# A change to a kernel

A Trainium2 kernel in Tile. Each change is traced through the code before it is run; then its result is given, and at the end why.

## The inputs

From the reference program:

~~~python
kernel_name = 'mk_cond_resid_d2_seqx_r2_223f79'
~~~

The reference program's inputs, by name, type and shape:

~~~text
x: float32 [2, 2048, 512]
itok_B_0_2: int32 [2]
itok_B_0_63: int32 [2]
L0_cond_wi: float32 [5, 512, 2048]
L0_cond_wo: float32 [5, 2048, 512]
L0_cond_swi: float32 [2, 512, 2048]
L0_cond_swo: float32 [2, 2048, 512]
L0_cond_g1: float32 [1536, 512]
L0_cond_g2: float32 [512, 3]
L1_cond_W: float32 [64, 512, 512]
L1_cond_b: float32 [64, 512]
~~~

## The kernel

This version passes the check below.

~~~python
from contextlib import ExitStack
import concourse.bass as bass
import concourse.tile as tile
from concourse import mybir
from concourse.masks import make_identity
from concourse._compat import with_exitstack
F32 = mybir.dt.float32
AF = mybir.ActivationFunctionType
ALU = mybir.AluOpType
AX = mybir.AxisListType
PSUM = bass.MemoryType.PSUM
DRAM = bass.MemoryType.DRAM
P = 128
TB = 1024
TQ = 256
NP = 7
ADD, SUB = ALU.add, ALU.subtract
SLOT_A = {1: 0, 2: 2, 4: 3, 3: 4, 5: 5, 6: 6, 7: 7}
SLOT_B = {1: 0, 2: 2, 3: 3, 4: 4, 5: 5, 6: 6, 7: 7}
PART_B = {1: 0, 2: 1, 3: 2, 4: 3, 5: 4, 6: 5, 7: 6}
PLAIN_A = {0: 0, 2: 1, 3: 2}
@with_exitstack
def cond_resid_kernel(
    ctx: ExitStack,
    tc: tile.TileContext,
    x: bass.AP,
    type_label: bass.AP,
    cat_ids: bass.AP,
    wi: bass.AP,
    wo: bass.AP,
    swi: bass.AP,
    swo: bass.AP,
    g1: bass.AP,
    g2: bass.AP,
    W: bass.AP,
    bvec: bass.AP,
    out: bass.AP,
):
    nc = tc.nc
    B, S, D = x.shape
    E, _, F = wi.shape
    NCAT = W.shape[0]
    NX = g2.shape[1]
    DC = D // P
    NG = F // P // 4
    NBB = S // TB
    NB = B * NBB
    assert DC == 4 and NG == 4
    const = ctx.enter_context(tc.tile_pool(name="const", bufs=1))
    qp = ctx.enter_context(tc.tile_pool(name="q", bufs=4))
    xp = ctx.enter_context(tc.tile_pool(name="xr", bufs=3))
    wp = ctx.enter_context(tc.tile_pool(name="w", bufs=12))
    snp = ctx.enter_context(tc.tile_pool(name="sn", bufs=6))
    topp = ctx.enter_context(tc.tile_pool(name="top", bufs=6))
    yp = ctx.enter_context(tc.tile_pool(name="y", bufs=1))
    bigp = ctx.enter_context(tc.tile_pool(name="big", bufs=1))
    iop = ctx.enter_context(tc.tile_pool(name="io", bufs=2))
    small = ctx.enter_context(tc.tile_pool(name="small", bufs=1))
    ps = ctx.enter_context(tc.tile_pool(name="ps", bufs=2, space=PSUM))
    dram = ctx.enter_context(tc.tile_pool(name="dram", bufs=1, space=DRAM))
    label, cat = [], []
    def read_ids():
        ids = const.tile([1, 2, B], type_label.dtype, name="ids")
        nc.sync.dma_start(out=ids[:, 0, :], in_=type_label.rearrange("(o b) -> o b", o=1))
        nc.sync.dma_start(out=ids[:, 1, :], in_=cat_ids.rearrange("(o b) -> o b", o=1))
        for b in range(B):
            label.append(nc.sync.value_load(ids[0:1, 0, b : b + 1], min_val=0, max_val=E - 1))
        for b in range(B):
            cat.append(nc.sync.value_load(ids[0:1, 1, b : b + 1], min_val=0, max_val=NCAT - 1))
    ident = const.tile([P, P], F32, name="ident")
    make_identity(nc, ident)
    ones = const.tile([P, P], F32, name="ones")
    nc.vector.memset(ones, 1.0)
    wi_v = wi.rearrange("e (c p) (r f) -> p (e c) r f", p=P, r=4)
    swi_v = swi.rearrange("e (c p) (r f) -> p (e c) r f", p=P, r=4)
    wo_v = wo.rearrange("e (r g p) d -> p (e r) g d", p=P, g=NG)
    swo_v = swo.rearrange("e (r g p) d -> p (e r) g d", p=P, g=NG)
    W_v = W.rearrange("e (c p) d -> p (e c) d", p=P)
    g1_v = g1.rearrange("(k p) d -> p k d", p=P)
    NE = 2 + B
    units = [(e, blk) for e in range(2) for blk in range(NB)]
    units += [(2 + b, b * NBB + t) for b in range(B) for t in range(NBB)]
    ws = {
        (e, kind, part): dram.tile(
            [P, 12 if part == "o" else 16, 512], F32, name=f"ws_{e}_{kind}_{part}"
        )
        for e in range(NE)
        for kind in range(2)
        for part in "ost"
    }
    xr = {blk: dram.tile([P, 16, TQ], F32, name=f"xr_{blk}") for blk in range(NB)}
    xs = {blk: dram.tile([P, NP, NP, TQ], F32, name=f"xs_{blk}") for blk in range(NB)}
    ys = {
        (j, blk): dram.tile([P, DC, TB], F32, name=f"ys_{j}_{blk}")
        for j in range(NX)
        for blk in range(NB)
    }
    def sums_a(eng, pick, put):
        a11, a12, a21, a22 = pick(0, 0), pick(1, 0), pick(0, 1), pick(1, 1)
        for o, i0, i1, op in (
            (put(5), a21, a22, ADD),
            (put(7), a11, a21, SUB),
            (put(6), put(5), a11, SUB),
            (put(3), a12, put(6), SUB),
        ):
            eng.tensor_tensor(o, i0, i1, op)
            yield
    class Prep:
        def __init__(self, e, kind):
            self.e, self.kind = e, kind
            self.todo = list(range(NG))
            self.left = {part: NG for part in "ost"}
            self.p, self.late, self.reading, self.free, self.since = [], [], 0, 0, 0
        def begin(self):
            if not self.todo:
                return
            g = self.todo.pop(0)
            self.since = clock[0]
            e, kind = self.e, self.kind
            t = bigp.tile([P, 2048], F32, tag="raw", bufs=1, name=f"pr_{e}_{kind}_{g}")
            raw = t.rearrange("p (q b d f) -> p q b d f", q=4, b=2, d=2)
            cols = slice(g * P, (g + 1) * P)
            for c in range(DC):
                if kind == 0 and e < 2:
                    src = swi_v[:, e * DC + c, :, cols]
                elif kind == 0:
                    src = wi_v[:, bass.ds(label[e - 2] * DC + c, 1), :, cols]
                    src = src.rearrange("p o r f -> p (o r) f")
                elif e < 2:
                    src = swo_v[:, e * 4 + c, g, :].rearrange("p (r f) -> p r f", r=4)
                else:
                    src = wo_v[:, bass.ds(label[e - 2] * 4 + c, 1), g, :]
                    src = src.rearrange("p o (r f) -> p (o r) f", r=4)
                src = src.rearrange("p (c d) f -> p c d f", c=2)
                a, b = divmod(c, 2)
                for k, q in enumerate((1, 2) if a else (0, 3)):
                    nc.sync.dma_start(out=raw[:, q, b, :, :], in_=src[:, k, :, :])
            place = lambda n: SLOT_A[n] - 4
            quad = {(0, 0): 0, (1, 0): 1, (1, 1): 2, (0, 1): 3}
            own = {}
            def view(part):
                if part not in own:
                    self.flush(1 << 30, part)
                    own[part] = bigp.tile(
                        [P, 1536 if part == "o" else 2048], F32, tag=part, bufs=1,
                        name=f"p{part}_{e}_{kind}_{g}",
                    )
                form = {
                    "s": "p (s b d f) -> p s b d f",
                    "o": "p (q s f) -> p q s f",
                    "t": "p (n s f) -> p n s f",
                }[part]
                return own[part].rearrange(form, s=4, f=P, **({"b": 2} if part == "s" else {}))
            def line(part, pick, put):
                gen = sums_a(nc.gpsimd, pick, put)
                def op(k):
                    next(gen)
                    if part != "t":
                        self.reading -= 1
                        self.free = clock[0] + 3
                    if k == 3:
                        self.late.append((clock[0] + 3, part, g, own[part]))
                return [lambda k=k: op(k) for k in range(4)]
            self.p += line(
                "o", lambda r, c: raw[:, 0:3, r, c, :], lambda n: view("o")[:, :, place(n), :]
            )
            self.p += line(
                "s", lambda r, c: raw[:, quad[r, c]], lambda n: view("s")[:, place(n)]
            )
            self.p += line(
                "t", lambda r, c: view("s")[:, :, r, c], lambda n: view("t")[:, :, place(n)]
            )
            self.reading = 8
        def flush(self, now, only="ost"):
            for job in list(self.late):
                due, part, g, t = job
                if due > now or part not in only:
                    continue
                self.late.remove(job)
                nc.sync.dma_start(
                    out=ws[self.e, self.kind, part][:, :, g * P : (g + 1) * P],
                    in_=t.rearrange("p (n f) -> p n f", f=P),
                )
                self.left[part] -= 1
        def step(self):
            self.flush(clock[0])
            done = self.can()
            if done:
                self.p.pop(0)()
            self.more()
            return done
        def can(self):
            return bool(self.p) and (len(self.p) != 12 or clock[0] >= self.since + 6)
        def more(self):
            if self.reading == 0 and (not self.p or clock[0] >= self.free):
                self.begin()
        def over(self):
            return not (self.todo or self.p or self.late)
        def force(self, part):
            self.more()
            while self.left[part]:
                if self.p:
                    self.p.pop(0)()
                self.more()
                if not self.p:
                    self.flush(1 << 30)
    xraw = {}
    def new_x(n):
        t = [xp.tile([P, 2, 4, TQ], F32, tag="xr", name=f"x_{n}_{a}") for a in range(2)]
        xraw[n] = t
        return t
    def keep_x(n):
        v = xr[units[n][1]].rearrange("p (a c q) f -> p a c q f", a=2, c=2)
        for a in range(2):
            nc.sync.dma_start(out=v[:, a], in_=xraw[n][a])
    def place_x(n, k, pt):
        q, h = divmod(k, 2)
        for a in range(2):
            nc.scalar.activation(
                xraw[n][a][:, :, q, h * P : (h + 1) * P], pt[:, 2 * a : 2 * a + 2, :], AF.Copy
            )
    def load_x(n, lag):
        blk = units[n][1]
        b, t0 = divmod(blk, NBB)
        new_x(n)
        xn = {}
        def fetch(k):
            r0 = t0 * TB + k * P
            xn[k] = iop.tile([P, D], F32, tag="xn", name=f"xn_{blk}_{k}")
            nc.scalar.dma_start(out=xn[k], in_=x[b, r0 : r0 + P, :])
        fetch(0)
        fetch(1)
        for _ in range(lag):
            yield
        for k in range(TB // P):
            pt = ps.tile([P, DC, P], F32, tag="m", name=f"pt_{blk}_{k}")
            for c in range(DC):
                nc.tensor.transpose(pt[:, c, :], xn[k][:, c * P : (c + 1) * P], ident)
            place_x(n, k, pt)
            if k + 2 < TB // P:
                fetch(k + 2)
            yield
        keep_x(n)
    later = []
    def first_x():
        new_x(0)
        half = [
            bigp.tile([P, 4, D], F32, tag=tag, bufs=1, name=f"xn_0_{h}")
            for h, tag in enumerate(("raw", "s"))
        ]
        def load(h, engines):
            src = x[0, h * 512 : (h + 1) * 512, :].rearrange("(k p) d -> p k d", p=P)
            for k, eng in zip((0, 2), engines):
                eng.dma_start(out=half[h][:, k : k + 2, :], in_=src[:, k : k + 2, :])
        load(0, (nc.sync, nc.scalar))
        later.append(lambda: load(1, (nc.sync, nc.sync)))
        for k in range(TB // P):
            h, k4 = divmod(k, 4)
            pt = ps.tile([P, DC, P], F32, tag="m", name=f"pt_0_{k}")
            for c in range(DC):
                nc.tensor.transpose(pt[:, c, :], half[h][:, k4, c * P : (c + 1) * P], ident)
            place_x(0, k, pt)
            if k in (3, 5, 7):
                yield
        keep_x(0)
    x_ops = {}
    def fetch_parts(n, i):
        t = xp.tile([P, NP, TQ], F32, tag="xr", name=f"xs_{n}_{i}")
        nc.sync.dma_start(out=t, in_=xs[units[n][1]][:, i - 1])
        for k in PART_B:
            x_ops[n, i, k] = t[:, PART_B[k], :]
    def keep_parts(n, i):
        o = xs[units[n][1]][:, i - 1]
        quad, sums = parts_of[n, i]
        nc.sync.dma_start(out=o[:, 0, :], in_=quad[:, 0, 0, :])
        nc.sync.dma_start(out=o[:, 1:3, :], in_=quad[:, 1, :, :])
        nc.sync.dma_start(out=o[:, 3:7, :], in_=sums)
    parts_of = {}
    def x_sums(n):
        v = [t.rearrange("p b (c d) f -> p b c d f", c=2) for t in xraw[n]]
        b11, b12, b21, b22 = (v[r][:, :, c] for r in range(2) for c in range(2))
        new = lambda k: topp.tile([P, 4, TQ], F32, tag="top", name=f"x{k}_{n}")
        def outer(o, i0, i1):
            for b in range(2):
                nc.gpsimd.tensor_tensor(o[:, b], i0[:, b], i1[:, b], SUB)
                yield
        def inner(i, quad):
            t = new(f"i{i}")
            s = lambda k: t[:, SLOT_B[k] - 4, :]
            pk = lambda r, c: quad[:, r, c, :]
            for k, i0, i1 in (
                (5, pk(0, 1), pk(0, 0)),
                (6, pk(1, 1), s(5)),
                (7, pk(1, 1), pk(0, 1)),
                (4, pk(1, 0), s(6)),
            ):
                x_ops[n, i, k] = s(k)
                nc.gpsimd.tensor_tensor(s(k), i0, i1, SUB)
                yield
            for k, (r, c) in {1: (0, 0), 2: (1, 0), 3: (1, 1)}.items():
                x_ops[n, i, k] = quad[:, r, c, :]
            parts_of[n, i] = (quad, t)
        sq = lambda t: t.rearrange("p (b d) f -> p b d f", b=2)
        yield from inner(1, b11)
        yield "next"
        if n == 0:
            yield from inner(2, b21)
            yield "next"
        t1, t2 = sq(new("t1")), sq(new("t2"))
        yield from outer(t1, b12, b11)
        yield from outer(t2, b22, t1)
        yield from inner(6, t2)
        yield "next"
        if n:
            yield from inner(2, b21)
            yield "next"
        yield from inner(5, t1)
        yield from outer(b12, b22, b12)
        yield "next"
        yield from inner(7, b12)
        yield from outer(b21, b21, t2)
        yield "next"
        yield from inner(4, b21)
        yield "next"
        yield from inner(3, b22)
        yield "next"
    MAKES = range(NB)
    SEQ_UP = [
        ("x", 1, 0), ("x", 1, 1), ("y", 5, 0), ("y", 5, 1), ("x", 6, 0), ("x", 6, 1),
        ("z", 2, 0), ("x", 7, 0), ("x", 7, 1), ("z", 2, 1), ("x", 4, 0), ("x", 4, 1),
        ("y", 3, 0), ("y", 3, 1),
    ]
    I_UP = lambda n: [1, 6, 2, 5, 7, 4, 3] if n else [1, 2, 6, 5, 7, 4, 3]
    I_DN = [1, 2, 3, 7, 6, 5, 4]
    SNAP = {6: "b", 7: "c"}
    SLOTS_DN = []
    for j, i in enumerate(I_DN):
        head = ("z2", "x6", "y5", "x7")
        if j == 0:
            head = ("x1", "y5", "x6", "z2", "x7")
        elif j == NP - 1:
            head = ("x6", "y5", "x7", "z2")
        SLOTS_DN += [(i, name) for name in head]
        if j + 1 < NP:
            SLOTS_DN.append((I_DN[j + 1], "x1"))
        SLOTS_DN += [(i, "x4"), (i, "y3")]
    K_UP = list(dict.fromkeys(k for _, k, _ in SEQ_UP))
    w_order = []
    for n in range(len(units)):
        w_order += [(n, 0, i, k) for i in I_UP(n) for k in K_UP]
        w_order += [(n, 1, i, int(name[1])) for i, name in SLOTS_DN]
    w_tiles, w_next = {}, [0]
    last_use = {(kind, i): at for at, (n, kind, i, k) in enumerate(w_order) if n == 0}
    clock = [0]
    preps = {}
    def ready(e, kind, part, need):
        if (e, kind) not in preps:
            return e == 0
        prep = preps[e, kind]
        if prep.left[part] and need:
            while prep_bg[0] is not prep:
                for other in "ost":
                    prep_bg[0].force(other)
                prep_bg.pop(0)
            prep.force(part)
        return not prep.left[part]
    def fetch_w(upto):
        while w_next[0] < min(upto, len(w_order)):
            n, kind, i, k = w_order[w_next[0]]
            e = units[n][0]
            si, sk = SLOT_A[i], SLOT_A[k]
            part = ("t" if sk >= 4 else "s") if si >= 4 else "o" if sk >= 4 else None
            if n == 0 and not begin.may(kind, i, k, w_used[0]):
                return
            if part and not ready(e, kind, part, w_next[0] < w_used[0] + 2):
                return
            w_next[0] += 1
            if n == 0 and begin.take(kind, i, k):
                continue
            t = wp.tile([P, NG, P], F32, tag="w", name=f"w_{n}_{kind}_{i}_{k}")
            flat = t.rearrange("p g f -> p (g f)")
            if si >= 4 and sk >= 4:
                nc.sync.dma_start(out=flat, in_=ws[e, kind, "t"][:, (si - 4) * 4 + sk - 4, :])
            elif si >= 4:
                nc.sync.dma_start(out=flat, in_=ws[e, kind, "s"][:, (si - 4) * 4 + sk, :])
            elif sk >= 4:
                nc.sync.dma_start(out=flat, in_=ws[e, kind, "o"][:, PLAIN_A[si] * 4 + sk - 4, :])
            else:
                (a, c), (b, d) = divmod(si, 2), divmod(sk, 2)
                row, col = 2 * a + b, 2 * c + d
                if kind == 0 and e < 2:
                    nc.sync.dma_start(out=flat, in_=swi_v[:, e * DC + row, col, :])
                elif kind == 0:
                    src = wi_v[:, bass.ds(label[e - 2] * DC + row, 1), col, :]
                    nc.sync.dma_start(out=flat, in_=src.rearrange("p o f -> p (o f)"))
                elif e < 2:
                    nc.sync.dma_start(
                        out=t, in_=swo_v[:, e * 4 + row, :, col * P : (col + 1) * P]
                    )
                else:
                    src = wo_v[:, bass.ds(label[e - 2] * 4 + row, 1), :, col * P : (col + 1) * P]
                    nc.sync.dma_start(out=t, in_=src.rearrange("p o g f -> p (o g) f"))
            w_tiles[n, kind, i, k] = t
    class First:
        def __init__(self, y):
            qa = qp.tile([P, 4096], F32, tag="q", name="first_a")
            qs = qp.tile([P, 4096], F32, tag="q", name="first_s")
            yf = y.rearrange("p c q t -> p (c q t)")
            cut = lambda t, h: t[:, h * 2048 : (h + 1) * 2048].rearrange(
                "p (b d f) -> p b d f", b=2, d=2
            )
            self.q = {(0, 1): cut(qa, 0), (0, 2): cut(yf, 0), (0, 4): cut(yf, 1), (0, 0): cut(qa, 1)}
            self.space = {5: cut(qs, 0), 6: cut(qs, 1), 7: self.q[0, 0], 3: self.q[0, 2]}
            self.late = []
            self.made = {}
            self.ahead = self.outer2(2)
            for i, (a, c) in ((1, (0, 0)), (0, (0, 1)), (4, (1, 1)), (2, (1, 0))):
                if i == 2:
                    later.pop()()
                nc.sync.dma_start(
                    out=self.q[0, i], in_=swi_v[:, 2 * a : 2 * a + 2, 2 * c : 2 * c + 2, :]
                )
        def second(self):
            for i, (a, c), tag in ((1, (0, 0), "raw"), (2, (1, 0), "o"), (0, (0, 1), "s"), (4, (1, 1), "t")):
                t = bigp.tile([P, 2048], F32, tag=tag, bufs=1, name=f"second_{i}")
                v = t.rearrange("p (b g d f) -> p b d g f", b=2, g=NG, d=2)
                self.q[1, i] = v
                for b in range(2):
                    nc.sync.dma_start(
                        out=t[:, b * 1024 : (b + 1) * 1024].rearrange("p (g f) -> p g f", g=NG),
                        in_=swo_v[:, 2 * a + b, :, c * 256 : (c + 1) * 256],
                    )
            t = xp.tile([P, 2048], F32, tag="xr", name="second_5")
            self.space2 = t.rearrange("p (b g d f) -> p b d g f", b=2, g=NG, d=2)
        def flush(self, keep=0):
            while len(self.late) > keep:
                o, t = self.late.pop(0)
                nc.sync.dma_start(out=o, in_=t)
        def sum_of(self, eng, kind, i, o, x0, x1, op):
            for b, d in ((0, 0), (1, 0), (0, 1), (1, 1)) if kind else ((0, slice(0, 2)), (1, slice(0, 2))):
                eng.tensor_tensor(o[:, b, d], x0[:, b, d], x1[:, b, d], op)
                yield
            self.q[kind, i] = o
            si = (SLOT_A[i] - 4) * 4
            for b in range(2) if kind else ():
                for d in range(2):
                    to = ws[0, kind, "s"][:, si + 2 * b + d, :].rearrange("p (g f) -> p g f", g=NG)
                    self.late.append((to, o[:, b, d]))
            if not kind:
                self.late.append(
                    (ws[0, kind, "s"][:, si : si + 4, :], o.rearrange("p b d f -> p (b d) f"))
                )
        def outer(self, which):
            q = {i: v for (kind, i), v in self.q.items() if kind == 0}
            for i in which:
                x0, x1, op = {
                    5: (q[0], q[4], ADD),
                    6: (q.get(5), q[1], SUB),
                    7: (q[1], q[0], SUB),
                    3: (q[2], q.get(6), SUB),
                }[i]
                for _ in self.sum_of(nc.vector, 0, i, self.space[i], x0, x1, op):
                    pass
                q[i] = self.q[0, i]
        def outer2(self, i):
            q = lambda k: self.q[1, k]
            make = lambda *args: self.sum_of(nc.gpsimd, 1, *args)
            if i == 2:
                yield from make(5, self.space2, q(0), q(4), ADD)
                yield from make(6, q(0), q(5), q(1), SUB)
            elif i == 3:
                yield from make(3, q(1), q(2), q(6), SUB)
            elif i == 7:
                yield from make(7, q(2), q(4), q(6), SUB)
        def may(self, kind, i, k, used):
            after = {(1, 3, 1): 1, (1, 7, 1): 2}.get((kind, i, k))
            return after is None or used > last_use[1, after]
        def take(self, kind, i, k):
            if kind == 1 and (i, k) in ((3, 1), (7, 1)):
                for _ in self.outer2(i):
                    pass
            quad = self.q[kind, i]
            blk = {n: quad[:, r, c] for n, (r, c) in
                   {1: (0, 0), 2: (1, 0), 0: (0, 1), 4: (1, 1)}.items()}
            if not kind:
                blk = {n: v.rearrange("p (g f) -> p g f", g=NG) for n, v in blk.items()}
            if k in (1, 2, 4):
                if kind == 1 or i in (1, 2, 5, 6):
                    w_tiles[0, kind, i, k] = blk[k]
                    return True
                self.flush()
                return False
            if k == 6 and (kind, i, 5) not in self.made:
                self.make(kind, i, 5, blk)
            if (kind, i, k) not in self.made:
                self.make(kind, i, k, blk)
            w_tiles[0, kind, i, k] = self.made[kind, i, k]
            return True
        def make(self, kind, i, k, blk):
            t = wp.tile([P, NG, P], F32, tag="w", name=f"w_0_{kind}_{i}_{k}")
            self.made[kind, i, k] = t
            x0, x1, op = {
                5: lambda: (blk[0], blk[4], ADD),
                6: lambda: (self.made[kind, i, 5], blk[1], SUB),
                7: lambda: (blk[1], blk[0], SUB),
                3: lambda: (blk[2], self.made[kind, i, 6], SUB),
            }[k]()
            eng = nc.gpsimd if kind == 1 or i in (4, 3) else nc.vector
            eng.tensor_tensor(t, x0, x1, op)
            self.flush(3 if kind else 1)
            si, sk = SLOT_A[i], SLOT_A[k] - 4
            if si < 4:
                o = ws[0, kind, "o"][:, PLAIN_A[si] * 4 + sk, :]
            else:
                o = ws[0, kind, "t"][:, (si - 4) * 4 + sk, :]
            self.late.append((o, t.rearrange("p g f -> p (g f)")))
    w_used = [0]
    def used_w():
        w_used[0] += 1
        fetch_w(w_used[0] + 12)
    prep_bg, other_bg = [], []
    def step(bg):
        while bg:
            try:
                next(bg[0][1])
                return
            except StopIteration:
                bg.pop(0)
    def prep_step():
        done = prep_bg[0].step()
        if prep_bg[0].over():
            prep_bg.pop(0)
        return done
    pace = [0.0]
    def prep_paced(rate):
        clock[0] += 1
        if prep_bg:
            prep_bg[0].flush(clock[0])
        pace[0] = min(pace[0] + rate, 4.0) if prep_bg else 0.0
        while prep_bg and pace[0] >= 1 and prep_step():
            pace[0] -= 1
    PULSES = 64
    pulse = const.tile([1, PULSES], F32, name="pulse")
    seen = const.tile([1, 1], F32, name="seen")
    pulses, debt = [0], [0]
    def prep_run(count):
        if not prep_bg:
            return
        debt[0] = min(debt[0] + count, 4) if count else 0
        most = count + 1
        ready = False
        while prep_bg and debt[0] and most:
            if prep_bg[0].can() and not ready:
                k = pulses[0] % PULSES
                pulses[0] += 1
                mark = pulse[:, k : k + 1]
                nc.vector.memset(mark, 0.0)
                nc.gpsimd.tensor_tensor(seen, mark, mark, ADD)
                ready = True
            if not prep_step():
                break
            debt[0] -= 1
            most -= 1
    def advance(gen, count=None):
        while count is None or count > 0:
            mark = next(gen, "next")
            if mark:
                return True
            if count is not None:
                count -= 1
        return False
    INNER = {11: (0, 0), 12: (0, 1), 21: (1, 0), 22: (1, 1)}
    def qtile(n, name):
        return qp.tile([P, 4096], F32, tag="q", name=f"{name}_{n}")
    def blk_of(t, cc):
        r, q = INNER[cc]
        o = (r * 2 + q) * 1024
        return t[:, o : o + 1024].rearrange("p (g t) -> p g t", g=NG)
    def quad_of(y, q):
        m1, n1 = INNER[q]
        v = y[:, 2 * m1 : 2 * m1 + 2, 2 * n1 : 2 * n1 + 2, :]
        return v.rearrange("p m q t -> p m (q t)")
    def make_tops(n, H, i, quad, tops, y=None):
        def b(cc):
            v = blk_of(H[quad], cc)
            return v if y is None else v.rearrange("p (a b) t -> p a (b t)", a=2)
        def new(k):
            if y is None:
                t = topp.tile([P, NG, TQ], F32, tag="top", name=f"t_{n}_{i}_{k}")
                tops[i, k] = [t[:, g, :] for g in range(NG)]
                return t
            v = quad_of(y, {5: 21, 6: 12, 7: 22, 4: 11}[k])
            tops[i, k] = [v[:, g // 2, g % 2 * TQ : (g % 2 + 1) * TQ] for g in range(NG)]
            return v
        t1 = new(5)
        nc.vector.tensor_tensor(t1, b(12), b(11), SUB)
        yield
        t2 = new(6)
        nc.vector.tensor_tensor(t2, b(22), t1, SUB)
        yield
        nc.vector.tensor_tensor(new(7), b(22), b(12), SUB)
        yield
        nc.vector.tensor_tensor(new(4), b(21), t2, SUB)
        yield
    def up(n, xg, tops, y):
        O = {}
        plan = {
            1: ("store", 11, None),
            6: ("acc", 21, 11 if n else 21),
            2: ("acc", 11, 11),
            5: ("store", 22, None),
            7: ("acc", 21, 21),
            4: ("acc", 21, 21),
            3: ("acc", 12, 12),
        }
        final = {2: 11, 4: 21, 3: 12}
        tg = iter(())
        for j, i in enumerate(I_UP(n)):
            mode, dst, src = plan[i]
            store = mode == "store"
            if dst not in O:
                O[dst] = qtile(n, f"h{dst}")
            if i == 5:
                O[12] = qtile(n, "h12")
            if n == 0 and i == 1:
                O[21] = qtile(n, "h21")
            half = lambda q, cc, d: blk_of(O[q], cc)[:, 2 * d : 2 * d + 2, :]
            bank, sn, seed = {}, {}, {}
            def relu(q, cc):
                v = blk_of(O[q], cc)
                nc.scalar.activation(v, v, AF.Relu)
            def wide(q, cc):
                o = blk_of(O[q], cc)
                nc.vector.tensor_tensor(o, blk_of(O[22], cc), blk_of(O[21], cc), ADD)
                if q == 22:
                    relu(22, cc)
            wides = {
                5: {11: (12, 11), 12: (12, 22), 13: (12, 21)},
                7: {1: (12, 12), 11: (22, 11), 13: (22, 22)},
                4: {1: (22, 21), 11: (22, 12)},
            }.get(i, {})
            done = False
            if i == (5 if n else 3):
                tg = make_tops(n, O, 1, 11, tops, y)
            top_at = {5: (2, 5), 3: (1, 11)}.get(i, ()) if n else (1, 3, 11, 13)
            for s, (bk, k, d) in enumerate(SEQ_UP):
                first = (bk, k) in (("x", 1), ("y", 5))
                if first:
                    bank[bk, d] = ps.tile(
                        [P, 2, TQ], F32, tag=bk, name=f"u{bk}_{n}_{i}_{d}"
                    )
                p = bank[bk, d]
                wt = w_tiles[n, 0, i, k]
                for g in range(2):
                    nc.tensor.matmul(
                        p[:, g, :],
                        lhsT=wt[:, 2 * d + g, :],
                        rhs=x_ops[n, i, k],
                        start=first and g == 0,
                        stop=True,
                        skip_group_check=True,
                    )
                if all(kk != k for _, kk, _ in SEQ_UP[s + 1 :]):
                    used_w()
                if k == 1:
                    z = bank["z", d] = ps.tile(
                        [P, 2, TQ], F32, tag="z", name=f"uz_{n}_{i}_{d}"
                    )
                    if store:
                        nc.scalar.activation(z, p, AF.Copy)
                    else:
                        nc.vector.tensor_tensor(z, p, half(src, 11, d), ADD)
                elif bk == "x" and k in SNAP:
                    t = snp.tile([P, 2, TQ], F32, tag="sn", name=f"us_{n}_{i}_{k}_{d}")
                    if store:
                        nc.scalar.activation(t, p, AF.Copy)
                    else:
                        nc.vector.tensor_tensor(
                            t, p, half(src, 12 if k == 6 else 22, d), ADD
                        )
                    sn[SNAP[k], d] = t
                    if k == 7:
                        nc.vector.tensor_tensor(
                            half(dst, 22, d), bank["y", d], t, ADD
                        )
                        if d == 1 and i in final:
                            relu(dst, 22)
                elif bk == "z":
                    nc.scalar.activation(
                        half(dst, 11, d), p, AF.Relu if i in final else AF.Copy
                    )
                elif k == 4:
                    if store:
                        nc.scalar.activation(half(dst, 21, d), p, AF.Copy)
                    else:
                        nc.vector.tensor_tensor(
                            half(dst, 21, d), p, half(src, 21, d), ADD
                        )
                    if d == 1 and i in final:
                        relu(dst, 21)
                elif k == 3:
                    nc.vector.tensor_tensor(half(dst, 12, d), p, sn["b", d], ADD)
                    if d == 1 and i in final:
                        relu(dst, 12)
                if s in wides:
                    wide(*wides[s])
                if n == 0 and i == 2:
                    for cc in {1: (11, 22), 2: (21,), 3: (12,)}.get(s, ()):
                        nc.scalar.activation(blk_of(O[21], cc), blk_of(O[11], cc), AF.Copy)
                if n == 0:
                    begin.outer({(2, 2): (7,), (6, 2): (3,)}.get((i, s), ()))
                    if (i, s) == (2, 2):
                        begin.second()
                    elif i in (5, 7) and s in (2, 5, 8, 11):
                        next(begin.ahead, None)
                    elif (i, s) == (4, 1):
                        for _ in begin.ahead:
                            pass
                if xg and j < 6 and not done and (
                    s >= 7 if i in (7, 4) else s % 2 == 0 or j == 0
                ):
                    done = advance(xg, 1)
                if s in top_at:
                    next(tg, None)
                prep_paced(RATE_UP[j])
                if n or j or s >= 7:
                    step(other_bg)
                if s == 4 and n not in MAKES and j + 2 < NP:
                    fetch_parts(n, I_UP(n)[j + 2])
            if xg and j < 6 and not done:
                advance(xg)
            if n in MAKES:
                keep_parts(n, i)
        for _ in tg:
            pass
        return O
    def down(n, H, tops, y, prepare):
        e, blk = units[n]
        plan = {
            1: ("store", 21, None),
            2: ("acc", 11, 21),
            3: ("store", 12, None),
            7: ("store", 22, None),
            6: ("acc", 21, 21),
            5: ("store", 22, None),
            4: ("acc", 21, 21),
        }
        quad = {1: 11, 2: 21, 3: 22, 7: 12, 6: 22, 5: 11, 4: 21}
        bank, sn = {}, {}
        def yb(q, cc):
            (m1, n1), (m2, n2) = INNER[q], INNER[cc]
            return y[:, 2 * m1 + m2, 2 * n1 + n2, :]
        def outer_sum(o, i0, i1, blocks=(11, 12, 22, 21)):
            for cc in blocks:
                bl = lambda q: blk_of(H[q], cc)
                nc.vector.tensor_tensor(bl(o), bl(i0), bl(i1), SUB)
                yield
        def y_sums(m2, *pairs):
            for q, r in pairs:
                o = quad_of(y, q)[:, m2, :]
                nc.vector.tensor_tensor(o, o, quad_of(y, r)[:, m2, :], ADD)
        def chain(*gens):
            for g in gens:
                yield from g
        def operand(i, k):
            if k in (1, 2, 3):
                v = blk_of(H[quad[i]], {1: 11, 2: 21, 3: 22}[k])
                return [v[:, g, :] for g in range(NG)]
            return tops[i, k]
        def slot(i, name):
            mode, dst, src = plan[i]
            store = mode == "store"
            bk, k = name[0], int(name[1])
            first = name in ("x1", "y5")
            if first:
                bank[i, bk] = ps.tile([P, TQ], F32, tag=bk, name=f"d{bk}_{n}_{i}")
            p = bank[i, bk]
            wt = w_tiles[n, 1, i, k]
            op = operand(i, k)
            for g in range(NG):
                nc.tensor.matmul(
                    p,
                    lhsT=wt[:, g, :],
                    rhs=op[g],
                    start=first and g == 0,
                    stop=True,
                    skip_group_check=True,
                )
            used_w()
            if k == 1:
                z = bank[i, "z"] = ps.tile([P, TQ], F32, tag="z", name=f"dz_{n}_{i}")
                if store:
                    nc.scalar.activation(z, p, AF.Copy)
                else:
                    nc.vector.tensor_tensor(z, p, yb(src, 11), ADD)
            elif bk == "x" and k in SNAP:
                t = sn[i, SNAP[k]] = snp.tile(
                    [P, TQ], F32, tag="sn", name=f"ds_{n}_{i}_{k}"
                )
                if store:
                    nc.scalar.activation(t, p, AF.Copy)
                else:
                    nc.vector.tensor_tensor(t, p, yb(src, 12 if k == 6 else 22), ADD)
                if k == 7:
                    nc.vector.tensor_tensor(yb(dst, 22), bank[i, "y"], t, ADD)
            elif bk == "z":
                nc.scalar.activation(yb(dst, 11), p, AF.Copy)
            elif k == 4:
                if store:
                    nc.scalar.activation(yb(dst, 21), p, AF.Copy)
                else:
                    nc.vector.tensor_tensor(yb(dst, 21), p, yb(src, 21), ADD)
            elif k == 3:
                nc.vector.tensor_tensor(yb(dst, 12), p, sn[i, "b"], ADD)
        tp = lambda i: make_tops(n, H, i, quad[i], tops)
        def mix(*gens):
            for g in gens:
                next(g, None)
                yield
        t1 = lambda *cc: outer_sum(11, 12, 11, cc)
        t2 = lambda *cc: outer_sum(22, 22, 11, cc)
        t3 = lambda *cc: outer_sum(12, 22, 12, cc)
        t4 = lambda *cc: outer_sum(21, 21, 22, cc)
        def seventh():
            t = tp(7)
            return mix(t, t, t, t3(21), t, t2(11), t2(12))
        def sixth():
            t = tp(6)
            return mix(t, t2(22), t, t, t2(21), t)
        jobs = {
            1: lambda: chain(tp(2), t1(11, 12, 21)),
            2: lambda: chain(t1(22), tp(3), t3(11, 12, 22)),
            3: seventh,
            7: sixth,
            6: lambda: chain(tp(5), t4(11, 12, 22, 21)),
            5: lambda: tp(4),
            4: lambda: iter(()),
        }
        sums = {5: ((12, 21), (21, 22)), 4: ((12, 22), (22, 21))}
        at, second = {}, {}
        for i in I_DN:
            own = [s for s, (ii, name) in enumerate(SLOTS_DN) if ii == i and name != "x1"]
            at[min(own)] = i
            second[min(own) + 2] = i
        at[0] = at.pop(1)
        job = iter(())
        for s, (i, name) in enumerate(SLOTS_DN):
            if s in at:
                for _ in job:
                    pass
                job = jobs[at[s]]()
                y_sums(0, *sums.get(at[s], ()))
            elif s in second:
                y_sums(1, *sums.get(second[s], ()))
            slot(i, name)
            next(job, None)
            if name == "z2" and i != 1:
                next(job, None)
            prepare(s)
            prep_paced(0.0)
            prep_run(RUN_DN.get((i, name), 0))
            step(other_bg)
        for _ in job:
            pass
        if n + 1 == len(units):
            return
        slot_y = 0 if e >= 2 else e + 1
        yf = y.rearrange("p c q t -> p c (q t)")
        if blk % NBB == 0:
            nc.vector.tensor_copy(gin[blk // NBB][:, slot_y, :], yf[:, :, 0])
        nc.sync.dma_start(out=ys[slot_y, blk], in_=yf)
    gin = [const.tile([P, NX, DC], F32, name=f"gin_{b}") for b in range(B)]
    gates = {}
    def gate(b, lag):
        g1t = [bigp.tile([P, 4, D], F32, tag=t, bufs=1, name=f"g1{t}_{b}") for t in ("raw", "o", "t")]
        for j in range(NX):
            nc.sync.dma_start(out=g1t[j], in_=g1_v[:, j * DC : (j + 1) * DC, :])
        g2b = bigp.tile([P, D, NX], F32, tag="s", bufs=1, name=f"g2b_{b}")
        nc.sync.dma_start(out=g2b, in_=g2.rearrange("(o d) n -> o d n", o=1).to_broadcast([P, D, NX]))
        for _ in range(lag):
            yield
        hid = small.tile([P, D], F32, tag="hid", name=f"hid_{b}")
        for k in range(NX * DC):
            j, c = divmod(k, DC)
            col = gin[b][:, j, c : c + 1]
            if k == 0:
                nc.vector.tensor_scalar(hid, g1t[j][:, c, :], col, None, ALU.mult)
            else:
                nc.vector.scalar_tensor_tensor(hid, g1t[j][:, c, :], col, hid, ALU.mult, ADD)
            yield
        for _ in range(3):
            yield
        pg = ps.tile([P, D], F32, tag="m", name=f"pg_{b}")
        nc.tensor.matmul(pg, lhsT=ones, rhs=hid, start=True, stop=True)
        yield
        act = bigp.tile([P, D], F32, tag="raw", bufs=1, name=f"act_{b}")
        nc.scalar.activation(act, pg, AF.Relu)
        yield
        prod = bigp.tile([P, NX, D], F32, tag="o", bufs=1, name=f"prod_{b}")
        for j in range(NX):
            nc.vector.tensor_tensor(prod[:, j, :], act, g2b[:, :, j], ALU.mult)
            yield
        logit = small.tile([P, NX], F32, tag="logit", name=f"logit_{b}")
        nc.vector.tensor_reduce(logit, prod, AX.X, ALU.add)
        mx = small.tile([P, 1], F32, tag="mx", name=f"mx_{b}")
        nc.vector.tensor_reduce(mx, logit, AX.X, ALU.max)
        nc.vector.tensor_scalar(logit, logit, mx, None, ALU.subtract)
        ex = small.tile([P, NX], F32, tag="ex", name=f"ex_{b}")
        nc.scalar.activation(ex, logit, AF.Exp)
        yield
        sm = small.tile([P, 1], F32, tag="sm", name=f"sm_{b}")
        nc.vector.tensor_reduce(sm, ex, AX.X, ALU.add)
        rs = small.tile([P, 1], F32, tag="rs", name=f"rs_{b}")
        nc.vector.reciprocal(rs, sm)
        g = small.tile([P, NX], F32, tag="g", name=f"g_{b}", bufs=2)
        nc.vector.tensor_scalar(g, ex, rs, None, ALU.mult)
        gates[b] = g
        yield
    NT = TB // P
    def layer1_weights(blk, lag, also=None):
        b = blk // NBB
        brow = small.tile([1, D], F32, tag="brow", name=f"brow_{blk}")
        nc.sync.dma_start(out=brow, in_=bvec[bass.ds(cat[b], 1), :])
        w1 = bigp.tile([P, DC, D], F32, tag="s", bufs=1, name=f"w1_{blk}")
        nc.sync.dma_start(out=w1, in_=W_v[:, bass.ds(cat[b] * DC, DC), :])
        bias = small.tile([P, D], F32, tag="bias", name=f"bias_{blk}")
        for k in range(lag):
            yield
            if k == 5 and also:
                also()
        for c in range(DC):
            v = w1[:, c, c * P : (c + 1) * P]
            nc.vector.tensor_tensor(v, v, ident, ADD)
        yield
        pb = ps.tile([P, D], F32, tag="m", name=f"pb_{blk}")
        nc.tensor.matmul(pb, lhsT=ones[0:1, :], rhs=brow, start=True, stop=True)
        nc.vector.tensor_copy(bias, pb)
        l1[blk] = (w1, bias)
        yield
    l1, po = {}, {}
    def layer1_mm(blk, t, mixed):
        po[t] = ps.tile([P, D], F32, tag="m", name=f"po_{blk}_{t}")
        for c in range(DC):
            nc.tensor.matmul(
                po[t], lhsT=mixed[c], rhs=l1[blk][0][:, c, :],
                start=(c == 0), stop=(c == DC - 1),
            )
    def layer1_put(blk, t):
        b, t0 = divmod(blk, NBB)
        o = iop.tile([P, D], F32, tag="xn", name=f"o_{blk}_{t}")
        nc.vector.tensor_tensor(o, po[t], l1[blk][1], ADD)
        r0 = t0 * TB + t * P
        nc.sync.dma_start(out=out[b, r0 : r0 + P, :], in_=o)
    def layer1(blk, lag):
        b = blk // NBB
        mixed = {}
        xv = xr[blk].rearrange("p (c q) t -> p c q t", c=DC)
        def fetch(t):
            m = bigp.tile(
                [P, 4, DC, P], F32, tag=("raw", "o", "t")[t % 3], bufs=1, name=f"mix_{blk}_{t}"
            )
            q, h = divmod(t, 2)
            nc.sync.dma_start(out=m[:, 3, :, :], in_=xv[:, :, q, h * P : (h + 1) * P])
            for j in range(NX):
                nc.sync.dma_start(
                    out=m[:, j, :, :], in_=ys[j, blk][:, :, t * P : (t + 1) * P]
                )
            mixed[t] = m
        def mix(t):
            m = mixed[t]
            for j in range(NX):
                nc.scalar.activation(
                    m[:, j, :, :], m[:, j, :, :], AF.Copy, scale=gates[b][:, j : j + 1]
                )
            yield
            for j in range(NX):
                nc.gpsimd.tensor_tensor(m[:, 3, :, :], m[:, 3, :, :], m[:, j, :, :], ADD)
                yield
        yield from layer1_weights(blk, lag, lambda: (fetch(0), fetch(1)))
        yield from mix(0)
        for t in range(NT):
            if t + 2 < NT:
                fetch(t + 2)
            if t + 1 < NT:
                yield from mix(t + 1)
            layer1_mm(blk, t, [mixed[t][:, 3, c, :] for c in range(DC)])
            yield
            yield
            layer1_put(blk, t)
            yield
    acc = {}
    def premix(blk, lag):
        b = blk // NBB
        acc["t"] = [xp.tile([P, 2, TB], F32, tag="xr", name=f"acc_{a}") for a in range(2)]
        src = xr[blk].rearrange("p (a c q) t -> p a c (q t)", a=2, c=2)
        for a in range(2):
            nc.sync.dma_start(out=acc["t"][a], in_=src[:, a])
        parts = [(j, h) for j in range(1, NX) for h in range(2)]
        got = {}
        def fetch(k):
            j, h = parts[k]
            got[k] = bigp.tile(
                [P, DC, 512], F32, tag=("raw", "o", "t")[k % 3], bufs=1, name=f"pm_{k}"
            )
            nc.sync.dma_start(out=got[k], in_=ys[j, blk][:, :, h * 512 : (h + 1) * 512])
        for k in range(3):
            fetch(k)
        yield from layer1_weights(blk, lag)
        for k, (j, h) in enumerate(parts):
            for c in range(DC):
                o = acc["t"][c // 2][:, c % 2, h * 512 : (h + 1) * 512]
                nc.vector.scalar_tensor_tensor(
                    o, got[k][:, c, :], gates[b][:, j : j + 1], o, ALU.mult, ADD
                )
                yield
            if k == 0:
                fetch(3)
    def last_mix(blk, y, t):
        b = blk // NBB
        yf = y.rearrange("p c q t -> p c (q t)")
        for a in range(2):
            o = acc["t"][a][:, :, t * P : (t + 1) * P]
            nc.vector.scalar_tensor_tensor(
                o, yf[:, 2 * a : 2 * a + 2, t * P : (t + 1) * P], gates[b][:, 0:1], o, ALU.mult, ADD
            )
    LAST = [4, 5, 6, 7, 0, 1, 2, 3]
    def last_layer1(blk, y):
        for j, t in enumerate(LAST):
            layer1_mm(blk, t, [acc["t"][c // 2][:, c % 2, t * P : (t + 1) * P] for c in range(DC)])
            if j + 2 < NT:
                last_mix(blk, y, LAST[j + 2])
            layer1_put(blk, t)
    RATE_UP = [0.36, 0.36, 0.36, 0.36, 0.24, 0.24, 0.36]
    RUN_DN = {(7, "x6"): 2, (4, "x6"): 2, (4, "y5"): 2}
    with tc.manual_schedule():
        zero = small.tile([1, 512], F32, tag="brow", name="zero")
        nc.vector.memset(zero, 0.0)
        for k in range(2):
            pz = ps.tile([P, 512], F32, tag="z", name=f"prime_{k}")
            nc.tensor.matmul(pz, lhsT=ones[0:1, :], rhs=zero, start=True, stop=True)
        y = yp.tile([P, DC, 4, TQ], F32, tag="y", name="y_0")
        x_rest = first_x()
        next(x_rest)
        begin = First(y)
        read_ids()
        xg = x_sums(0)
        advance(xg)
        fetch_w(7)
        begin.outer((5, 6))
        fetch_w(12)
        other_bg.append(("x0", x_rest))
        for n, (e, blk) in enumerate(units):
            if n == 0:
                for e0, k0 in [(e0, k0) for e0 in range(1, NE) for k0 in range(2)]:
                    preps[e0, k0] = Prep(e0, k0)
            tops = {}
            if n:
                y = yp.tile([P, DC, 4, TQ], F32, tag="y", name=f"y_{n}")
            H = up(n, xg, tops, y)
            coming = {}
            def prepare(s, n=n, y=y):
                m = n + 1
                if n == 0 and s == 30:
                    preps[1, 0].begin()
                elif n == 0 and s == len(SLOTS_DN) - 1:
                    begin.flush()
                    prep_bg.extend(preps.values())
                if m == len(units):
                    if s == 0:
                        other_bg.append(("pre", premix(units[n][1], 10)))
                    elif s == len(SLOTS_DN) - 2:
                        while other_bg:
                            step(other_bg)
                        for t in LAST[:2]:
                            last_mix(units[n][1], y, t)
                    return
                if m in MAKES:
                    if s == 0:
                        coming["x"] = load_x(m, 2)
                    if s % 2 == 0:
                        next(coming.get("x", iter(())), None)
                    if s == 44:
                        for _ in coming.get("x", ()):
                            pass
                        coming["s"] = x_sums(m)
                    if s >= 44 and "r" not in coming and advance(coming["s"], 1):
                        coming["r"] = True
                elif s in (30, 38):
                    fetch_parts(m, I_UP(m)[(s - 30) // 8])
            down(n, H, tops, y, prepare)
            if n + 1 < len(units):
                xg = coming.get("s")
                if xg and "r" not in coming:
                    advance(xg)
            if e >= 2:
                b = e - 2
                while prep_bg:
                    for part in "ost":
                        prep_bg[0].force(part)
                    prep_bg.pop(0)
                if blk % NBB == 0:
                    other_bg.append((f"g{b}", gate(b, 8)))
                if n + 1 < len(units):
                    other_bg.append((f"l{blk}", layer1(blk, 14)))
        while other_bg:
            step(other_bg)
        last_layer1(blk, y)
_INS = [
    'x', 'itok_B_0_2', 'itok_B_0_63', 'L0_cond_wi', 'L0_cond_wo', 'L0_cond_swi',
    'L0_cond_swo', 'L0_cond_g1', 'L0_cond_g2', 'L1_cond_W', 'L1_cond_b',
]
def kernel(**inputs):
    import numpy as _np
    import concourse.bacc as _bacc
    import concourse.tile as _tile
    from concourse.bass_utils import run_bass_kernel_spmd as _run
    nc = _bacc.Bacc("TRN2", target_bir_lowering=False, num_devices=1)
    arrays, args = {}, []
    for name in _INS:
        a = _np.ascontiguousarray(inputs[name])
        arrays[f"in_{name}_dram"] = a
        args.append(
            nc.dram_tensor(
                f"in_{name}_dram", a.shape, mybir.dt.from_np(a.dtype), kind="ExternalInput"
            ).ap()
        )
    out = nc.dram_tensor("out_0_dram", inputs['x'].shape, F32, kind="ExternalOutput").ap()
    with _tile.TileContext(nc) as tc:
        cond_resid_kernel(tc, *args, out)
    r = _run(nc, [arrays], core_ids=[0])
    return r.results[0]["out_0_dram"]
~~~

## The check

Each version is built for the chip and then run in the instruction-level simulator with its race detector on. The run must end, and the outputs must be finite and agree with the reference within bounds. A version can fail by a data race, a semaphore race, a deadlock, NaN or inf, wrong values, a read of memory that it has not written, or a refusal by the build. The simulator fills memory that was never written with NaN and refuses most reads of bytes that still belong to an earlier tile. Tile gives a tile its slot at its first write; tiles of one tag take their slots in the order in which the code first writes them, while other ready work may be reordered; a deadlock over slots is found when the kernel is built.

## Change 1, to the kernel above

~~~diff
--- before.py
+++ after.py
@@ -515,9 +515,11 @@
                 o = ws[0, kind, "t"][:, (si - 4) * 4 + sk, :]
             self.late.append((o, t.rearrange("p g f -> p (g f)")))
     w_used = [0]
+    def ahead(used):
+        return used + 6 if used < 4 * NP else min(used + 12, 5 * NP + 2 * (used - 4 * NP))
     def used_w():
         w_used[0] += 1
-        fetch_w(w_used[0] + 12)
+        fetch_w(ahead(w_used[0]))
     prep_bg, other_bg = [], []
     def step(bg):
         while bg:
@@ -708,7 +710,7 @@
                     for cc in {1: (11, 22), 2: (21,), 3: (12,)}.get(s, ()):
                         nc.scalar.activation(blk_of(O[21], cc), blk_of(O[11], cc), AF.Copy)
                 if n == 0:
-                    begin.outer({(2, 2): (7,), (6, 2): (3,)}.get((i, s), ()))
+                    begin.outer({(1, 9): (6,), (2, 2): (7,), (6, 2): (3,)}.get((i, s), ()))
                     if (i, s) == (2, 2):
                         begin.second()
                     elif i in (5, 7) and s in (2, 5, 8, 11):
@@ -723,7 +725,7 @@
                 if s in top_at:
                     next(tg, None)
                 prep_paced(RATE_UP[j])
-                if n or j or s >= 7:
+                if n or j or s >= 4:
                     step(other_bg)
                 if s == 4 and n not in MAKES and j + 2 < NP:
                     fetch_parts(n, I_UP(n)[j + 2])
@@ -1046,8 +1048,7 @@
         xg = x_sums(0)
         advance(xg)
         fetch_w(7)
-        begin.outer((5, 6))
-        fetch_w(12)
+        begin.outer((5,))
         other_bg.append(("x0", x_rest))
         for n, (e, blk) in enumerate(units):
             if n == 0:
~~~

### Trace

1. The diff, hunk by hunk.
- `ahead(used)` replaces the fixed lookahead of 12 in `used_w`. It is 6 below 28 uses, then `min(used + 12, 35 + 2*(used - 28))`. It moves the `take`/`make` calls, the `w` tag (12 bufs), and the reads of `First`'s quadrants in tag `q` (4 bufs) and `y`.
- `begin.outer((6,))` moves to (i, s) = (1, 9); it writes `qs` half 1.
- `step(other_bg)` starts at s = 4 for n = 0, j = 0. This touches PSUM tag `m`, `xraw[0]`, and `s`.
- Before the loop only `outer((5,))` remains, and `fetch_w(12)` is gone.

2. Is quadrant 6 written before its first reader? `K_UP` is [1,5,6,2,7,4,3] and `I_UP(0)` is [1,2,6,5,7,4,3]. So i=2 has entries 7..13, i=6 14..20, i=5 21..27 and i=7 28..34. At i=1, s=9 the finished weights are 1, 5, 6, 7, 2 (slots s=1, 3, 5, 8, 9), so `w_used` = 5 and the bound is 11. Entry 14 needs bound 15, i.e. `w_used` = 9. `outer((6,))` reads `q.get(5)`, stored by the first `outer`, and `q[1]`. Closed by `self.q[kind, i] = o` running before entry 14.

3. Do the entries of i=1 and i=2 arrive in time? `fetch_w(7)` covers 0..6. The first `used_w` asks for 7 (nothing new), the second for 8. At i=2 the first matmul has `w_used` = 7 and bound 13, so entry 7 is there. Every use has at least six entries ahead. Closed.

4. Does the earlier `x_rest` stepping break anything? Before the loop, k=0..3 are done. Now s=4 does k=4,5, s=5 does k=6,7, and s=6 does `keep_x`. The load of `half[1]` was issued by `later.pop()()` in `First.__init__`, before any of this. `x_sums` reaches `outer(t1, b12, b11)` only at j=1, and `begin.second()` takes `raw` and `s` at (2, 2). Both come later. Closed.

5. `outer((7,))` at (2, 2) writes `self.space[7]`, which is `self.q[0, 0]` = `cut(qa, 1)`. So quadrant 7 lives in tile `first_a`. Quadrants 5 and 6 live in `first_s`. `outer((3,))` at (6, 2) overwrites quadrant 2 in place; by then `w_used` = 15, so all of i=2 has been taken. That overwrite closes.

6. Who else wants tag `q`? Its four slots go to `first_a`, `first_s`, `h11` and `h21` (the last two created at i=1). At i=5 come `O[22] = qtile(...)` and `O[12]`. With `h11` and `h21` live (i=5's successors 7, 4, 3 still read them), `h22` needs a slot that a `First` tile gives up. When is it first written? i=5 is "store": s=6 ("z", 2, 0) runs `nc.scalar.activation(half(dst, 11, d), p, ...)`. That is the first write of `h22`.

7. Are all reads of `first_a` before that write? At i=5 `w_used` starts at 21; it is 22 after s=1, 23 after s=3, and 24 after s=5. The old bound was 35 at s=3 and 36 at s=5, so entries 28..34 (all of i=7) had been made by then. The new bound is 24 + 6 = 30: only (7,1) and (7,5) are taken. Still to come are:
- (7,6), reading `blk[1]`, at `w_used` = 25 (s=8)
- (7,7), reading `blk[1]` and `blk[0]`, at 27 (s=11)
- (7,3), reading `blk[2]`, at 28 (s=13)

All these `blk` views are of `self.q[0, 7]`, inside `first_a`.

8. Could `h22` take the slot of `first_s` instead? Weights (5,1), (5,2), (5,4) are direct views of quadrant 5 (`w_tiles[0, kind, i, k] = blk[k]`), and the matmuls of k=4 run at s=10 and 11. So `first_s` is also live at s=6. No slot is free.

9. Could later work be pulled ahead to free it? `make` for i=7 is on `nc.vector`. Ahead of the (7,6) make in VectorE's order stands, at s=7, `nc.vector.tensor_tensor(half(dst, 22, d), bank["y", d], t, ADD)`, itself a write of `h22`. The Trainium skill's PSUM page calls the VectorE queue strict FIFO, and this body is under `tc.manual_schedule()`. The `h22` write therefore waits for the release of `first_a`, the release waits for VectorE reads at s=8 to s=13, and those stand behind an `h22` write on the same engine. That is a cycle.

10. Remaining places. For later units the bound is `used + 12` again: at 33 both forms give 45, and above that the minimum is `used + 12`. The `w` slot order is unchanged, and a shorter lookahead needs fewer live `w` tiles. `may` and `last_use` act on kind 1, where the lookahead is unchanged. Nothing new there.

11. Weighing. The moved `outer((6,))` and the earlier x transposes close. The shorter lookahead leaves reads of quadrant 7 after the first write of `h22`, with all four `q` slots live. This holds on the code's order whatever the timing. No stale read is reached, because the slot is never released. The forecast is a slot deadlock found while the kernel is built.

Verdict before the run: it deadlocks (chance of passing: 4 in 100).

### Result

The version deadlocked.

~~~text
DeadlockException: Deadlock detected!
Tile h22_0_535 (needed by I-578, InstActivation from kernel.py::691) is waiting for a slot of tag 'q' of pool 'q' (bufs=4); all of that tag's slots are held by first_a_188, first_s_189, h11_0_252, h21_0_253.
If the tiles on a line above must be live at the same time, raise bufs= for their tag or give some of them another tag.
  line 1129, in kernel: with _tile.TileContext(nc) as tc:
~~~

## Trying a fix

Trace steps 7 to 9 found this: h22_0_535, first written by I-578, waits while first_a_188, first_s_189, h11_0_252 and h21_0_253 hold tag q's four slots. The ramp in `ahead` must reach bound 35 by 24 uses, so it starts at 21.

~~~diff
--- before.py
+++ after.py
@@ -517,5 +517,5 @@
     w_used = [0]
     def ahead(used):
-        return used + 6 if used < 4 * NP else min(used + 12, 5 * NP + 2 * (used - 4 * NP))
+        return used + 6 if used < 3 * NP else min(used + 12, 5 * NP + 2 * (used - 3 * NP - 3))
     def used_w():
         w_used[0] += 1
~~~

Bounds at 21 to 24 uses become 29, 31, 33 and 35, so (7,3) is made at s=5, before `h22` is written at s=6. So `first_a` can be released. From 25 uses the bound is `used + 12`, and it never exceeds the 12-entry window that the `w` tag carried before. The later `h12` write at s=11 follows the last quadrant 5 matmul. A fault hidden behind the deadlock remains the main risk. Chance of passing: 88 in 100.

The patched version passed the check.

The run confirms the forecast: with the seven entries of i=7 taken by s=5, the build finds no deadlock and the check passes; the patched version was not run on a chip. The patch cures the fault for the check. It gives up part of the shorter lookahead: from 25 uses the distance is 12 again, where the change reached that only at 33. Below 21 uses it stays at 6. The moved `outer((6,))` and the earlier `step(other_bg)` were not tested alone.

## Why change 1 failed

The rule that decides the case is the check's: a tile gets its slot at its first write. So each read of an earlier tile that must free the slot has to be able to finish without that write. Before the change, `fetch_w(w_used[0] + 12)` protected these lines: it gave bound 35 already at s=3 of i=5, so the last read of `first_a` came before the first write of `h22`.

On a chip. The build stops while the instructions are being ordered, so no program exists and nothing reaches a chip.

The trace in hindsight. The forecast named the real cause. Steps 6 to 9 decided it, and they hold; the counts 24, 25, 27 and 28 recompute correctly.

One statement is false. Step 3 says "Every use has at least six entries ahead". With bound `used + 6` the six normally include the entry in use, so as a rule only five lie beyond it. At s=7 and s=8 of i=1 only four do, because k=7 is in use there while k=2, which stands ahead of it in `K_UP`, is counted as used only at s=9. The closure of step 3 still holds.

The failing run does not test the moved `outer((6,))` or the earlier transposes of steps 2 and 4. Those lines also stand in the patched version, which passed. No second fault showed.

To carry over. When a prefetch distance is shortened and the fetch also computes from staging tiles, find, under the new distance, the reads of the staging tile whose slot the next tile of its tag needs once all slots are held, and check that they can finish without that next tile's first write.
